# A change to a kernel

A Trainium2 kernel in raw Bass for eight cores. Each change is traced through the code before it is run; then its result is given, and at the end why.

## The kernel

This version passes the check below. Parts that the changes do not touch are left out, as marked.

~~~python
# ... lines 1 to 4 stand in the diff
F32R = mybir.dt.float32r
BF16 = mybir.dt.bfloat16
ALU = mybir.AluOpType
ACT = mybir.ActivationFunctionType
AX_X = mybir.AxisListType.X
P = 128
CORES = 8
L, D = 512, 256
NT = L // P
KT = D // P
HALF = L // 2
ORDER, HID = 2, 64
NFFT = 2 * L
# ... lines 18 to 23 left out
NH, DH = 8, 32
HT = P // DH
CAP = 15.0
DEN_EPS, RMS_EPS = 5e-5, 1e-6
V1 = DH + 1
HV = NH * V1
GV = HT * V1
PAIRS = (NT - 1) * NT // 2
NEN = PAIRS + (NT - 1) + NT
NEG = -1e30
FF = 1024
# ... lines 35 to 51 stand in the diff
FF_AHEAD = 4
def second_folds(j, cs):
    return ((cs + j) % 2,) if j < FJ // 2 else (0, 1)
# ... lines 55 to 61 left out
def transform_tables():
# ... lines 63 to 76 left out
    hs = np.sin(2 * np.pi / NFFT * np.outer(m, k))
# ... lines 78 to 87 left out
def tables():
    fwd, inv, sums, diffs, fsum = transform_tables()
    line = np.linspace(0.0, 1.0, L, dtype=np.float32)
    moments = np.ones((2, FJ, P), np.float32)
    for i in range(2):
# ... lines 93 to 108 stand in the diff
    def mark(self, ins):
        self.n += 1
        ins.then_inc(self.sem, 1)
    def then(self, ins):
        self.mark(ins)
        self.eng.wait_ge(self.sem, self.n)
def decoder_layer(nc, t_in, c_in, out):
    main = ExitStack()
    with main:
        def put(stack, name, shape, dt=F32):
            return stack.enter_context(nc.sbuf_tensor(name, shape, dt))
        def sb(name, shape, dt=F32):
            return put(main, name, shape, dt)
        def sem(name):
            return main.enter_context(nc.semaphore(name))
        bank = [main.enter_context(nc.psum_tensor(f"bank{i}", [P, 512], F32)) for i in range(8)]
# ... lines 125 to 127 left out
        rb = sb("rb", [P, NT, D])
        ob = sb("ob", [P, NT, D])
        stats = sb("stats", [P, 3, NT, 6])
# ... lines 131 to 137 stand in the diff
        ones = sb("ones", [P, P])
        awake = sb("awake", [P, L], BF16)
        onesrow = sb("onesrow", [NH, L])
# ... lines 141 to 151 left out
        w2n = sb("w2n", [P, FT * D])
        w1q = sb("w1q", [P, KT * FF], F32R)
        w2q = sb("w2q", [P, FT * D], F32R)
# ... lines 155 to 157 left out
        ctx = sb("ctx", [P, NT, D])
        k_t = sb("k_t", [P, KT, L])
        cv = sb("cv", [P, NT, NH, V1])
# ... lines 161 to 168 stand in the diff
        fw2 = put(pa, "fw2", [P, D])
        fb2 = put(pa, "fb2", [P, ORDER, D])
# ... lines 171 to 200 left out
        pb = ExitStack()
        qn = put(pb, "qn", [P, NT, D])
# ... lines 203 to 213 stand in the diff
        mx = put(pb, "mx", [NH, L])
# ... lines 215 to 226 stand in the diff
        ng = put(pb, "ng", [P, NT, NH, DH])
        hout = put(pb, "hout", [P, NT, NH, DH])
        tiny = put(pb, "tiny", [P, 8, NT, NH])
        pb.close()
        pc = ExitStack()
        x3 = put(pc, "x3", [P, NT, D])
# ... lines 233 to 235 left out
        ffh = put(pc, "ffh", [P, 4, HALF], F32R)
        ffl = put(pc, "ffl", [P, 4, HALF], F32R)
        pc.close()
        own_v, own_p = sem("own_v"), sem("own_p")
# ... lines 240 to 247 stand in the diff
        s_kvp, s_kvt = sem("s_kvp"), sem("s_kvt")
        s_feat, s_silu, s_fold = sem("s_feat"), sem("s_silu"), sem("s_fold")
        s_midp, s_mid, s_fs, s_fsa, s_fsv, s_filt, s_filta = (sem(n) for n in (
# ... lines 251 to 257 left out
        s_unf, s_gm, s_gmp, s_vsum, s_v1 = sem("s_unf"), sem("s_gm"), sem("s_gmp"), sem("s_vsum"), sem("s_v1")
        s_g2p, s_g2 = sem("s_g2p"), sem("s_g2")
        s_minus, s_eo, s_v2, s_v2p, s_op, s_res = (sem(n) for n in ("s_minus", "s_eo", "s_v2", "s_v2p", "s_op", "s_res"))
# ... lines 261 to 289 stand in the diff
            for i in range(2):
                sp.dma_start(res[:, 2 * i:2 * i + 2], x[i]).then_inc(s_ldx[i], 16)
            sp.dma_start(sums[:], c_in["sums"]).then_inc(s_ldsum, 16)
            sp.dma_start(diffs[:], c_in["diffs"]).then_inc(s_lddif, 16)
            for o in range(ORDER):
                rows = slice(o * HID, (o + 1) * HID)
# ... lines 296 to 302 left out
            sp.dma_start(w2n[:].rearrange("p (f n) -> p f n", f=FT),
                         t_in["w2_t"].rearrange("(f p) n -> p f n", p=P)).then_inc(s_w2, 16)
            sp.dma_start(wout[:], t_in["w_out_t"].rearrange("(k p) n -> p k n", p=P)).then_inc(s_wout, 16)
            sp.dma_start(wg[:], t_in["gate_t"].rearrange("(k p) n -> p k n", p=P)).then_inc(s_gate, 16)
# ... lines 307 to 313 stand in the diff
            sp.dma_start(b1c[:], t_in["b1"].rearrange("(f p) -> p f", p=P),
                         allow_slow_non_contiguous=True).then_inc(s_late, 16)
# ... lines 316 to 320 left out
        def _(pool):
# ... lines 322 to 327 left out
            for n, value in enumerate((1.0, -1.0)):
                own.then(pool.memset(sign[:, n:n + 1], value))
# ... lines 330 to 335 stand in the diff
            def inverse_root(n, i, two):
                pool.wait_ge(s_var, n)
                pool.tensor_tensor(rstd[:, i, two], var[:, i, two], half[:, 0:len(range(NT)[two])], ALU.pow).then_inc(s_rstd, 1)
# ... lines 339 to 368 left out
            n, to = conv_tokens(2), gated_tokens(2)
            own.then(pool.tensor_tensor(ypm[:, 1, :, n], eo[:, 0, :, n], eo[:, 1, :, n], ALU.subtract))
            pool.tensor_tensor(v2[:, :, to], ypm[:, 1, :, n], g2[:, :, to], ALU.mult).then_inc(s_v2p, 1)
# ... lines 372 to 385 stand in the diff
                i0 = c * (c + 1) // 2
                w = en[:, i0:i0 + c + 1].unsqueeze(3).to_broadcast([P, c + 1, NH, V1])
                pool.tensor_tensor(vs[:, i0:i0 + c + 1], cv[:, 0:c + 1], w, ALU.mult).then_inc(s_vs, 1)
            weighted(0)
# ... lines 390 to 408 stand in the diff
            residual_bias(1)
        @block.scalar
        def _(act):
# ... lines 412 to 478 left out
            def take_off(i, wn, wq):
                act.wait_ge(s_qc, i + 1)
                act.activation(wq[:], wn[:], ACT.Identity, bias=rounder[:]).then_inc(s_quant, 1)
# ... lines 482 to 491 left out
            act.activation(kvt[:], bank[3][0:2 * NH, :], ACT.Identity, bias=gb[:, 0:1]).then_inc(s_kvt, 1)
            for i in range(2):
                act.wait_ge(s_qtp, 2 * i + 1)
# ... lines 495 to 570 stand in the diff
                    upper(1)
                f, b = n % FT, FF_BANKS[n % 4]
                act.wait_ge(s_fp, n + 1)
# ... lines 574 to 581 stand in the diff
            def stay_awake(n, where):
                for _ in range(n):
                    pe.matmul(bank[where][:], awake[:, 0:P], awake[:], start=True, stop=True)
# ... lines 585 to 615 left out
            def filters(i, banks):
                for n in range(2 * i, 2 * i + 2):
                    for o, where in enumerate(banks):
                        rows = slice(o * HID, (o + 1) * HID)
# ... lines 620 to 764 left out
            for i in range(2):
                pe.wait_ge(s_qt, i + 1)
                pe.wait_ge(s_qtv, i + 1)
# ... lines 768 to 852 stand in the diff
                    for k in range(KT):
# ... lines 854 to 894 stand in the diff
                    for n in tiles:
                        i, f = n // FT, n % FT
                        two = slice(i * HALF, (i + 1) * HALF)
# ... lines 898 to 906 left out
            def project(n):
                i, f = n // FT, n % FT
                pe.wait_ge(s_fr, n + 1)
                for a in range(2):
# ... lines 911 to 928 stand in the diff
                if n == FT - 3:
                    tokens_up(1)
# ... lines 931 to 940 left out
        def _(dve):
# ... lines 942 to 1120 left out
            normalise(4, 1, res2, qn, s_qn, slice(0, NT, 3))
            for i in range(2):
# ... lines 1123 to 1185 stand in the diff
                own.mark(dve.scalar_tensor_tensor(d2[:, two], den[:, two], RMS_EPS, den[:, two], ALU.mult, ALU.mult))
            def squares_summed(t):
                dve.wait_ge(s_sq, t + 1)
                own.mark(dve.tensor_reduce(ms[:, t:t + 1], sq[:, t:t + 1], AX_X, ALU.add))
# ... lines 1190 to 1202 stand in the diff
            def lower(i):
                two = slice(i * HALF, (i + 1) * HALF)
# ... lines 1205 to 1208 left out
            def hidden_lower(n0, n1):
                for n in range(n0, n1):
                    dve.wait_ge(s_fr, n + 1)
                    dve.tensor_tensor(ffl[:, n % 4], ff[:, n % 4], ffh[:, n % 4].bitcast(F32), ALU.subtract).then_inc(s_fl, 1)
            def result(tiles):
                i = tiles.start // 2
# ... lines 1215 to 1265 stand in the diff
            hidden_lower(3, FT)
            lower(1)
# ... lines 1268 to 1272 left out
def kernel(x, ctx_1024, L0_attn_W_in, L0_attn_W_out, L0_attn_f_w1, L0_attn_f_b1, L0_attn_f_w2, L0_attn_f_b2,
# ... lines 1274 to 1277 left out
    x, ctx = lay(x), lay(ctx_1024)
# ... lines 1279 to 1289 left out
    dram = lambda name, a, kind="ExternalInput": nc.dram_tensor(name, a.shape, mybir.dt.from_np(a.dtype), kind=kind).ap()
    t_in = {n: dram(f"in_{n}_dram", a) for n, a in per_core[0].items()}
    c_in = {n: dram(f"table_{n}_dram", a) for n, a in consts.items()}
# ... lines 1293 to 1298 left out
~~~

## The check

Each version is built for the chip and then run in the instruction-level simulator with its race detector on. The run must end, and the outputs must be finite and agree with the reference within bounds. A version can fail by a data race, a semaphore race, a deadlock, NaN or inf, wrong values, a read of memory that it has not written, or a refusal by the build. The simulator fills memory that was never written with NaN and refuses most reads of bytes that still belong to an earlier tile.

## Change 1, to the kernel above

~~~diff
--- before.py
+++ after.py
@@ -1,4 +1,5 @@
 from contextlib import ExitStack
+import math
 import numpy as np
 from concourse import mybir
 F32 = mybir.dt.float32
@@ -35,17 +36,17 @@
 FT = FF // P
 Q_EPS = 1e-5
 ROUND = 1.5 * 2.0**23
-X3_BANKS = ((4, 5), (6, 2))
+X3_BANKS = ((5, 2), (6, 4))
 TWINS = NH // 2
 DECAYS = 2 * TWINS
-DECAY_BANKS = tuple((3, 7, 6)[n % 3] for n in range(DECAYS))
-EXPONENT_MASKED = (1, 2, 5, 6)
+DECAY_BANKS = tuple((3, 7)[n % 2] for n in range(DECAYS))
+SCORE_BANKS = (0, 1, 4, 5, 2, 4, 5, 2)
+VALUE_BANKS = (0, 1, 6, 4)
+OUT_BANKS = (5, 2)
 BOUND = 1e30
 UNFOLDED = (1, 2, 0, 3)
 PROJECTED_BANKS = (0, 1, 2, 6)
-SCORE_BANKS = (0, 1, 4, 5)
-VECTOR_SCORES = (0, 1, 6, 7)
-SCALAR_SCORES = (2, 3, 4, 5)
+TAKEN = 4
 FF_STEPS = 2 * FT
 FF_BANKS = (0, 1, 3, 7)
 RESULTS = (slice(0, 2), slice(2, 3), slice(3, 4))
@@ -93,16 +94,18 @@
         m = np.arange(i * P, (i + 1) * P)
         moments[0, 2 * i], moments[0, 2 * i + 1] = line[m], line[np.where(m, L - m, HALF)]
     s, t = np.arange(P)[:, None], np.arange(P)[None, :]
-    mask = np.tile(np.where(s <= t, 0.0, NEG), (1, 2)).astype(np.float32)
-    causal = (s <= t).astype(np.float32)
+    mask = np.where(s <= t, 0.0, NEG).astype(np.float32)
     head = np.arange(P)[:, None] // DH == np.arange(GV)[None, :] // V1
     heads = (head / np.sqrt(DH)).astype(np.float32)
     pick = np.zeros((P, NH, 2), np.float32)
     for h in range(NH):
         for c in range(2):
             pick[2 * DH * c + h, h, c], pick[2 * DH * c + DH + h, h, c] = 1.0, 1.0
+    spread = np.zeros((NH, KT, P), np.float32)
+    for h in range(NH):
+        spread[h, h // HT, h % HT * DH:(h % HT + 1) * DH] = 1.0
     return {"fwd": fwd, "inv": inv, "sums": sums, "diffs": diffs, "fsum": fsum, "moments": moments,
-            "mask": mask, "causal": causal, "heads": heads, "pick": pick}
+            "mask": mask, "spread": spread, "heads": heads, "pick": pick}
 class Own:
     def __init__(self, eng, sem):
         self.eng, self.sem, self.n = eng, sem, 0
@@ -131,7 +134,8 @@
         mv = sb("mv", [P, 3, NT, 2])
         var = sb("var", [P, 3, NT])
         rstd = sb("rstd", [P, 3, NT])
-        half = sb("half", [P, NT])
+        half = sb("half", [P, 2 * NH])
+        shift = sb("shift", [P, 2])
         rounder = sb("rounder", [P, 1])
         ident = sb("ident", [P, P])
         identb = sb("identb", [P, P], BF16)
@@ -161,8 +165,8 @@
         mx2 = sb("mx2", [P, L], F32R)
         pick = sb("pick", [P, NH, 2], F32R)
         aw2 = sb("aw2", [P, 2, P], F32R)
-        mask = sb("mask", [P, HALF], BF16)
-        causal = sb("causal", [P, P])
+        mask = sb("mask", [P, P], BF16)
+        spread = sb("spread", [NH, KT, P])
         heads = sb("heads", [P, GV])
         pa = ExitStack()
         fspec = put(pa, "fspec", [P, FC])
@@ -203,11 +207,9 @@
         q_t = put(pb, "q_t", [P, KT, L])
         th = put(pb, "th", [P, NT, 2 * NH])
         pre = put(pb, "pre", [P, NT, 2 * NH])
-        fabs = put(pb, "fabs", [P, NT, NH])
         fexp = put(pb, "fexp", [P, NT, NH])
         fln = put(pb, "fln", [P, NT, NH])
         fone = put(pb, "fone", [P, NT, NH])
-        fmin = put(pb, "fmin", [P, NT, NH])
         lsg = put(pb, "lsg", [P, NT, NH])
         lf = put(pb, "lf", [NH, L])
         aw = put(pb, "aw", [NH, L])
@@ -215,12 +217,12 @@
         nmx = put(pb, "nmx", [NH, NT])
         msum = put(pb, "msum", [NH, L])
         ek = put(pb, "ek", [NH, NEN, P])
-        en = put(pb, "en", [P, PAIRS + NT - 1, NH])
+        en = put(pb, "en", [P, PAIRS, NH])
         floor = put(pb, "floor", [P, NT, NH])
         vs = put(pb, "vs", [P, PAIRS, NH, V1])
         bd = put(pb, "bd", [P, KT, NT - 1, GV])
-        inter = put(pb, "inter", [P, NT - 1, NH, V1])
-        sc = put(pb, "sc", [P, NH, L])
+        q_s = put(pb, "q_s", [P, KT, NT - 1, P])
+        edec = put(pb, "edec", [P, DECAYS, L])
         pmat = put(pb, "pmat", [P, NH, L])
         num = put(pb, "num", [P, NT, NH, V1])
         sq = put(pb, "sq", [P, NT, NH, DH])
@@ -240,8 +242,8 @@
         s_ldx = [sem(f"s_ldx{i}") for i in range(2)]
         s_ldf, s_ldsum, s_lddif, s_ldw2, s_win, s_fwd, s_inv, s_wout = (sem(n) for n in (
             "s_ldf", "s_ldsum", "s_lddif", "s_ldw2", "s_win", "s_fwd", "s_inv", "s_wout"))
-        s_ctx, s_keys, s_gate, s_w1, s_w2, s_late, s_causal, s_cast, s_out = (sem(n) for n in (
-            "s_ctx", "s_keys", "s_gate", "s_w1", "s_w2", "s_late", "s_causal", "s_cast", "s_out"))
+        s_ctx, s_keys, s_gate, s_w1, s_w2, s_late, s_spread, s_cast, s_out = (sem(n) for n in (
+            "s_ctx", "s_keys", "s_gate", "s_w1", "s_w2", "s_late", "s_spread", "s_cast", "s_out"))
         s_awake, s_ident, s_sign = (sem(n) for n in ("s_awake", "s_ident", "s_sign"))
         s_ldb2, s_ldfs, s_fb0, s_fixed, s_biased = (sem(n) for n in ("s_ldb2", "s_ldfs", "s_fb0", "s_fixed", "s_biased"))
         s_wkv, s_gain, s_floor = sem("s_wkv"), sem("s_gain"), sem("s_floor")
@@ -261,29 +263,23 @@
         s_gathered = sem("s_gathered")
         s_qs, s_qp, s_qr, s_qa, s_qc, s_quant = (sem(n) for n in ("s_qs", "s_qp", "s_qr", "s_qa", "s_qc", "s_quant"))
         s_qn, s_qtp, s_qt, s_qtv, s_gp, s_th = (sem(n) for n in ("s_qn", "s_qtp", "s_qt", "s_qtv", "s_gp", "s_th"))
-        s_fabs, s_fexp, s_fln, s_gi, s_lsg, s_rowi, s_rowf = (sem(n) for n in (
-            "s_fabs", "s_fexp", "s_fln", "s_gi", "s_lsg", "s_rowi", "s_rowf"))
-        s_sc, s_sca, s_scv, s_aw, s_awh, s_mx, s_ms, s_split, s_aw0 = (sem(n) for n in (
-            "s_sc", "s_sca", "s_scv", "s_aw", "s_awh", "s_mx", "s_ms", "s_split", "s_aw0"))
-        s_ek, s_ent, s_en, s_vs, s_st, s_bd, s_ip, s_in = (sem(n) for n in (
-            "s_ek", "s_ent", "s_en", "s_vs", "s_st", "s_bd", "s_ip", "s_in"))
-        s_dx, s_ed, s_pm, s_pv, s_num, s_numa, s_sq, s_ng = (sem(n) for n in (
-            "s_dx", "s_ed", "s_pm", "s_pv", "s_num", "s_numa", "s_sq", "s_ng"))
-        s_rms, s_rln, s_rf, s_rb = sem("s_rms"), sem("s_rln"), sem("s_rf"), sem("s_rb")
+        s_rf, s_u, s_fln, s_gi, s_lsg, s_rowi, s_rowf = (sem(n) for n in (
+            "s_rf", "s_u", "s_fln", "s_gi", "s_lsg", "s_rowi", "s_rowf"))
+        s_sc, s_aw, s_awh, s_awl, s_mxs, s_mx, s_ms = (sem(n) for n in ("s_sc", "s_aw", "s_awh", "s_awl", "s_mxs", "s_mx", "s_ms"))
+        s_ek, s_qk, s_fl2, s_ent, s_en, s_vs, s_st, s_bd, s_qb, s_qs2 = (sem(n) for n in (
+            "s_ek", "s_qk", "s_fl2", "s_ent", "s_en", "s_vs", "s_st", "s_bd", "s_qb", "s_qs2"))
+        s_dx, s_ed, s_pm, s_pv, s_num, s_sq, s_ng = (sem(n) for n in (
+            "s_dx", "s_ed", "s_pm", "s_pv", "s_num", "s_sq", "s_ng"))
+        s_rms, s_root, s_rb = sem("s_rms"), sem("s_root"), sem("s_rb")
         s_x3, s_xp, s_xh, s_xl, s_fp, s_fr, s_fl, s_fo, s_ob = (sem(n) for n in (
             "s_x3", "s_xp", "s_xh", "s_xl", "s_fp", "s_fr", "s_fl", "s_fo", "s_ob"))
         block = main.enter_context(nc.Block())
         def wait_weighed(eng, n):
             eng.wait_ge(s_pm, n + 1)
-        def wait_scored(eng, h):
-            if h in VECTOR_SCORES:
-                eng.wait_ge(s_scv, VECTOR_SCORES.index(h) + 1)
-            else:
-                eng.wait_ge(s_sca, SCALAR_SCORES.index(h) + 1)
         def weighed(n):
-            i, h = n // TWINS, 2 * (n % TWINS)
-            two, hs = slice(i * HALF, (i + 1) * HALF), slice(h, h + 2)
-            return pmat[:, hs, two], sc[:, hs, two], bank[DECAY_BANKS[n]][:].rearrange("p (h t) -> p h t", h=2)
+            i, h = n // TWINS, n % TWINS
+            pair = lambda tile: tile.rearrange("p (h t) -> p h t", h=2)
+            return pmat[:, h::HT, i * HALF:(i + 1) * HALF], pair(edec[:, n]), pair(bank[SCORE_BANKS[n]][:])
         @block.sync
         def _(sp):
             x = t_in["x"].rearrange("(i t p) d -> i p t d", i=2, p=P)
@@ -307,7 +303,7 @@
             sp.dma_start(gb[:], t_in["gate_b"].unsqueeze(1), allow_slow_non_contiguous=True).then_inc(s_gate, 16)
             sp.dma_start(k_t[:], t_in["ctx_t"].rearrange("(k p) t -> p k t", p=P)).then_inc(s_keys, 16)
             sp.dma_start(ctx[:], t_in["ctx"].rearrange("(t p) d -> p t d", p=P)).then_inc(s_ctx, 16)
-            sp.dma_start(causal[:], c_in["causal"]).then_inc(s_causal, 16)
+            sp.dma_start(spread[:], c_in["spread"]).then_inc(s_spread, 16)
             sp.dma_start(heads[:], c_in["heads"]).then_inc(s_late, 16)
             sp.dma_start(gain[:], t_in["norm_w"].partition_broadcast(P)).then_inc(s_late, 16)
             sp.dma_start(b2c[:], t_in["b2"].partition_broadcast(P)).then_inc(s_late, 16)
@@ -330,6 +326,8 @@
             own.then(pool.memset(sign[0:1, 0:2], 0.0))
             for n, value in enumerate((1.0, -1.0, 1.0)):
                 own.mark(pool.memset(sign[0:1, 2 + n:3 + n], value))
+            pool.memset(shift[:, 0:1], -CAP)
+            pool.memset(shift[:, 1:2], -0.5 * math.log(DH))
             pool.wait_ge(own_p, own.n)
             pool.memset(rounder[:], -ROUND).then_inc(s_sign, 1)
             pool.memset(ones[:], 1.0)
@@ -372,14 +370,18 @@
             inverse_root(3, 1, slice(1, 3))
             inverse_root(4, 1, slice(0, NT, 3))
             pool.wait_ge(s_ctx, 16)
+            pool.wait_ge(s_qn, NT)
             pool.tensor_copy(cv[:, :, :, 0:DH], ctx[:].rearrange("p t (h e) -> p t h e", h=NH))
             pool.wait_ge(s_late, 64)
             pool.tensor_scalar(gain1[:], gain[:], 1.0, None, ALU.add).then_inc(s_gain, 1)
             pool.wait_ge(s_gain, 1)
-            pool.wait_ge(s_awh, 1)
-            pool.tensor_tensor(aw2[DH:DH + NH], aw[:].rearrange("h (i c s) -> h i c s", i=2, c=2)[:, :, 0],
-                               aw2[0:NH].bitcast(F32), ALU.subtract).then_inc(s_aw0, 1)
-            pool.wait_ge(s_split, 2)
+            def row_lowers(i):
+                pool.wait_ge(s_awh, 2 * i + 1)
+                pool.tensor_tensor(aw2[DH:DH + NH, i], aw[:, i * HALF:i * HALF + P], aw2[0:NH, i].bitcast(F32),
+                                   ALU.subtract).then_inc(s_awl, 1)
+            row_lowers(0)
+            row_lowers(1)
+            pool.wait_ge(s_mxs, 2)
             pool.tensor_tensor(msum[:], lf[:], mx[:], ALU.add).then_inc(s_ms, 1)
             pool.wait_ge(s_en, 1)
             def weighted(c):
@@ -390,19 +392,22 @@
             weighted(1)
             weighted(2)
             def gained(t):
-                if t == 0:
-                    pool.wait_ge(s_numa, 1)
-                else:
-                    pool.wait_ge(s_num, t)
+                pool.wait_ge(s_num, t + 1)
                 pool.tensor_tensor(ng[:, t], num[:, t, :, 0:DH], gain1[:].rearrange("p (h e) -> p h e", h=NH), ALU.mult).then_inc(s_ng, 1)
+            def norm_roots(i):
+                two = slice(2 * i, 2 * i + 2)
+                pool.wait_ge(s_rms, i + 1)
+                pool.tensor_tensor(tiny[:, 7, two], tiny[:, 4, two], half[:].rearrange("p (t h) -> p t h", t=2), ALU.pow).then_inc(s_root, 1)
             def residual_bias(i):
                 two = slice(2 * i, 2 * i + 2)
                 pool.tensor_tensor(rb[:, two], res3[:, two], b2c[:].unsqueeze(1).to_broadcast([P, 2, D]), ALU.add).then_inc(s_rb, 1)
             gained(0)
             gained(1)
+            norm_roots(0)
             inverse_root(5, 2, slice(0, 2))
             gained(2)
             gained(3)
+            norm_roots(1)
             inverse_root(6, 2, slice(2, 4))
             pool.wait_ge(s_xl, 2 * KT)
             residual_bias(0)
@@ -495,76 +500,71 @@
                 act.activation(q_t[:, 0, i * HALF:(i + 1) * HALF], bank[(6, 4)[i]][:, i * HALF:(i + 1) * HALF], ACT.Copy).then_inc(s_qt, 1)
             act.wait_ge(s_gp, 1)
             act.activation(th[:], bank[3][:, 0:NT * 2 * NH].rearrange("p (c n) -> p c n", c=NT), ACT.Exp, scale=2.0 / CAP).then_inc(s_th, 1)
-            act.wait_ge(s_fabs, 1)
-            act.activation(fexp[:], fabs[:], ACT.Exp, scale=-1.0).then_inc(s_fexp, 1)
-            act.wait_ge(s_fexp, 1)
+            def take_off_part(n):
+                cols = slice(n * FT * D // TAKEN, (n + 1) * FT * D // TAKEN)
+                act.wait_ge(s_qc, 2)
+                return act.activation(w2q[:, cols], w2n[:, cols], ACT.Identity, bias=rounder[:])
+            act.wait_ge(s_rf, 1)
+            act.activation(fexp[:], th[:, :, NH:2 * NH], ACT.Exp, scale=2.0 * CAP, bias=shift[:, 0:1]).then_inc(s_u, 1)
+            act.wait_ge(s_u, 1)
             act.activation(fln[:], fexp[:], ACT.Ln, bias=ones[:, 0:1]).then_inc(s_fln, 1)
-            def scores(h):
-                act.wait_ge(s_sc, h + 1)
-                act.activation(sc[:, h], bank[SCORE_BANKS[h % HT]][:], ACT.Copy, scale=float(DH) ** -0.5).then_inc(s_sca, 1)
-            scores(2)
-            act.wait_ge(s_aw, 1)
-            for c in range(2):
-                act.activation(aw2[2 * DH * c:2 * DH * c + NH],
-                               aw[:].rearrange("h (i c s) -> h i c s", i=2, c=2)[:, :, c], ACT.Copy).then_inc(s_awh, 1)
-            scores(3)
-            scores(4)
-            scores(5)
+            take_off_part(0)
+            take_off_part(1)
+            def row_uppers(i):
+                act.wait_ge(s_aw, i + 1)
+                two = aw[:, i * HALF:(i + 1) * HALF].rearrange("h (c s) -> h c s", c=2)
+                for c in range(2):
+                    act.activation(aw2[2 * DH * c:2 * DH * c + NH, i], two[:, c], ACT.Copy).then_inc(s_awh, 1)
+            def decays(n):
+                act.wait_ge(s_dx, n + 1)
+                act.activation(edec[:, n], bank[DECAY_BANKS[n]][:], ACT.Exp, bias=shift[:, 1:2]).then_inc(s_ed, 1)
+            def query_rows(c):
+                return act.activation(ek[:, PAIRS + c - 1], mx[:, c * P:(c + 1) * P], ACT.Exp, scale=-1.0,
+                                      bias=mx[:, c * P - 1:c * P])
+            row_uppers(0)
+            act.wait_ge(s_mxs, 1)
+            query_rows(1).then_inc(s_qk, 1)
+            decays(0)
+            row_uppers(1)
+            decays(1)
+            decays(2)
             act.wait_ge(s_mx, 1)
             for c in range(NT - 1):
                 i0 = c * (c + 1) // 2
                 last = act.activation(ek[:, i0:i0 + c + 1].rearrange("h c s -> h (c s)"), aw[:, 0:(c + 1) * P], ACT.Exp,
                                       bias=nmx[:, c:c + 1])
             last.then_inc(s_ek, 1)
-            def decays(n):
-                act.wait_ge(s_dx, n + 1)
-                act.activation(bank[DECAY_BANKS[n]][:], bank[DECAY_BANKS[n]][:], ACT.Exp).then_inc(s_ed, 1)
-            decays(0)
-            decays(1)
+            decays(3)
             act.wait_ge(s_ent, 1)
-            act.activation(en[:, 0:PAIRS], bank[2][:, 0:PAIRS * NH].rearrange("p (n r) -> p n r", r=NH), ACT.Copy).then_inc(s_en, 1)
-            decays(2)
-            decays(3)
-            for c in range(1, NT):
-                act.activation(ek[:, PAIRS + c - 1], mx[:, c * P:(c + 1) * P], ACT.Exp, scale=-1.0,
-                               bias=mx[:, c * P - 1:c * P])
+            act.activation(en[:], bank[6][:, 0:PAIRS * NH].rearrange("p (n r) -> p n r", r=NH), ACT.Copy).then_inc(s_en, 1)
+            decays(4)
+            query_rows(2)
+            query_rows(3).then_inc(s_qk, 1)
             act.wait_ge(s_ms, 1)
             act.activation(ek[:, PAIRS + NT - 1:NEN].rearrange("h c s -> h (c s)"), msum[:], ACT.Exp,
-                           scale=-1.0).then_inc(s_ek, 1)
-            decays(4)
+                           scale=-1.0).then_inc(s_fl2, 1)
+            decays(5)
+            def numerators(c):
+                act.wait_ge(s_pv, c + 1)
+                source = bank[VALUE_BANKS[c]][:, 0:HV].rearrange("p (h e) -> p h e", h=NH)
+                act.activation(num[:, c], source, ACT.Copy).then_inc(s_num, 1)
+                act.activation(sq[:, c], source[:, :, 0:DH], ACT.Square).then_inc(s_sq, 1)
+            numerators(0)
+            decays(6)
             act.wait_ge(s_ent, 2)
-            act.activation(en[:, PAIRS:], bank[2][:, PAIRS * NH:(PAIRS + NT - 1) * NH].rearrange("p (n r) -> p n r", r=NH),
-                           ACT.Copy).then_inc(s_en, 1)
-            act.activation(floor[:], bank[2][:, (PAIRS + NT - 1) * NH:NEN * NH].rearrange("p (n r) -> p n r", r=NH),
-                           ACT.Copy, bias=DEN_EPS).then_inc(s_floor, 1)
-            decays(5)
-            def squares(n, tiles):
-                if n:
-                    act.wait_ge(s_num, n)
-                return act.activation(sq[:, tiles], num[:, tiles, :, 0:DH], ACT.Square)
-            act.wait_ge(s_pv, 1)
-            act.activation(num[:, 0], bank[4][:, 0:HV].rearrange("p (h e) -> p h e", h=NH), ACT.Copy).then_inc(s_numa, 1)
-            act.wait_ge(s_numa, 1)
-            squares(0, slice(0, 1)).then_inc(s_sq, 1)
-            def guess(i):
-                two = slice(2 * i, 2 * i + 2)
-                act.wait_ge(s_rms, i + 1)
-                act.activation(tiny[:, 5, two], tiny[:, 4, two], ACT.Ln).then_inc(s_rln, 1)
-                act.wait_ge(s_rln, i + 1)
-                act.activation(tiny[:, 6, two], tiny[:, 5, two], ACT.Exp, scale=-0.5).then_inc(s_rf, 1)
-            squares(1, slice(1, 2)).then_inc(s_sq, 1)
-            decays(6)
-            guess(0)
+            act.activation(floor[:], bank[6][:, 0:NT * NH].rearrange("p (n r) -> p n r", r=NH), ACT.Copy, bias=DEN_EPS).then_inc(s_floor, 1)
             decays(7)
+            numerators(1)
+            take_off_part(2)
+            take_off_part(3).then_inc(s_quant, 1)
             def upper(i):
                 two = slice(i * HALF, (i + 1) * HALF)
                 for k in range(KT):
                     act.wait_ge(s_xp, 2 * i + k + 1)
                     act.activation(x3h[:, k, two], bank[X3_BANKS[i][k]][:, two], ACT.Copy).then_inc(s_xh, 1)
-            take_off(1, w2n, w2q)
+            numerators(2)
+            numerators(3)
             upper(0)
-            squares(2, slice(2, 3)).then_inc(s_sq, 1)
-            squares(3, slice(3, 4)).then_inc(s_sq, 1)
             act.wait_ge(s_late, 64)
             for n in range(FF_STEPS):
                 if n == FT:
@@ -574,8 +574,6 @@
                 if n >= 4:
                     act.wait_ge(s_fo, n - 3)
                 act.activation(ffh[:, n % 4], bank[b][:, 0:HALF], ACT.Relu, bias=b1c[:, f:f + 1])
-                if n == 1:
-                    guess(1)
                 act.activation(ff[:, n % 4], bank[b][:, 0:HALF], ACT.Relu, bias=b1c[:, f:f + 1]).then_inc(s_fr, 1)
         @block.tensor
         def _(pe):
@@ -768,85 +766,58 @@
                 for c in range(2 * i, 2 * i + 2):
                     last = gates(c)
             last.then_inc(s_gp, 1)
-            def scores(*pair):
-                for h in pair:
-                    if h - HT in VECTOR_SCORES:
-                        pe.wait_ge(s_scv, VECTOR_SCORES.index(h - HT) + 1)
-                    elif h >= HT:
-                        pe.wait_ge(s_sca, SCALAR_SCORES.index(h - HT) + 1)
-                for c in range(NT):
-                    t = slice(c * P, (c + 1) * P)
-                    for h in pair:
-                        rows, k = slice(h % HT * DH, (h % HT + 1) * DH), h // HT
-                        last = pe.matmul(bank[SCORE_BANKS[h % HT]][:, t], k_t[rows, k, t], q_t[rows, k, t], start=True, stop=True,
-                                         tile_position=(rows.start, 0))
-                        if c == NT - 1:
-                            last.then_inc(s_sc, 1)
-            def rows(src, where):
-                for c in range(NT):
-                    last = pe.transpose(bank[where][0:NH, c * P:(c + 1) * P], src[:, c], ident[:])
-                return last
-            pe.wait_ge(s_res, NT)
-            scores(0, 1)
-            stay_awake(1, 7)
-            pe.wait_ge(s_gi, 1)
-            rows(pre[:, :, 0:NH], 6).then_inc(s_rowi, 1)
-            stay_awake(1, 7)
-            pe.wait_ge(s_lsg, 1)
-            rows(lsg[:], 2).then_inc(s_rowf, 1)
-            stay_awake(4, 7)
-            scores(2, 3)
-            stay_awake(3, 7)
-            scores(4, 5)
-            stay_awake(3, 7)
-            scores(6, 7)
+            def scores(n):
+                i, h, where = n // TWINS, n % TWINS, SCORE_BANKS[n]
+                rows = slice(h * DH, (h + 1) * DH)
+                for c in range(2):
+                    t = slice(i * HALF + c * P, i * HALF + (c + 1) * P)
+                    for k in range(KT):
+                        last = pe.matmul(bank[where][:, (2 * k + c) * P:(2 * k + c + 1) * P], k_t[rows, k, t], q_t[rows, k, t],
+                                         start=True, stop=True, tile_position=(rows.start, 0))
+                last.then_inc(s_sc, 1)
+            def rows(src, where, c):
+                return pe.transpose(bank[where][0:NH, c * P:(c + 1) * P], src[:, c], ident[:])
             def decay(n):
-                i = n // TWINS
-                if n >= 3:
-                    wait_weighed(pe, n - 3)
-                if n == 0:
-                    pe.wait_ge(s_aw0, 1)
-                    pe.wait_ge(s_split, 2)
+                i, h, where = n // TWINS, n % TWINS, bank[DECAY_BANKS[n]]
+                if n >= 2:
+                    pe.wait_ge(s_ed, n - 1)
+                pe.wait_ge(s_awl, i + 1)
+                pe.wait_ge(s_mxs, i + 1)
+                pe.matmul(where[:], identb[:], mask[:].unsqueeze(1).to_broadcast([P, 4, P]), start=True, stop=False,
+                          skip_group_check=True)
+                pe.matmul(where[:], aw2[:, i], pick[:, h::HT].unsqueeze(3).to_broadcast([P, 2, 2, P]), start=False, stop=False,
+                          skip_group_check=True)
                 for e in range(2):
-                    h, out_ = 2 * (n % TWINS) + e, bank[DECAY_BANKS[n]][:, e * HALF:(e + 1) * HALF]
-                    if n in EXPONENT_MASKED:
-                        pe.matmul(out_, identb[:], mask[:], start=True, stop=False, skip_group_check=True)
-                    pe.matmul(out_, aw2[:, i], pick[:, h].unsqueeze(2).to_broadcast([P, 2, P]), start=n not in EXPONENT_MASKED, stop=False,
-                              skip_group_check=True)
-                    last = pe.matmul(out_, pick[:, h, 0:1].to_broadcast([P, P]), mx2[:, i * HALF:(i + 1) * HALF], start=False, stop=True,
-                                     skip_group_check=True)
+                    last = pe.matmul(where[:, e * HALF:(e + 1) * HALF], pick[:, h + e * HT, 0:1].to_broadcast([P, P]),
+                                     mx2[:, i * HALF:(i + 1) * HALF], start=False, stop=True, skip_group_check=True)
                 last.then_inc(s_dx, 1)
-            def remainders(n0, n1):
-                for n in range(n0, n1):
-                    last = pe.transpose(bank[2][:, n * NH:(n + 1) * NH], ek[:, n], ident[0:NH, 0:NH])
-                last.then_inc(s_ent, 1)
-            def states(i):
+            def query_decays(where, at, c0, c1):
                 for k in range(KT):
-                    for c in ((0,), (1, 2))[i]:
-                        for j in range(c + 1):
-                            last = pe.matmul(bank[k][:, c * GV:(c + 1) * GV], ctx[:, j, k * P:(k + 1) * P],
-                                             vs[:, c * (c + 1) // 2 + j].rearrange("p h e -> p (h e)")[:, k * GV:(k + 1) * GV],
-                                             start=(j == 0), stop=(j == c))
-                    last.then_inc(s_st, 1)
-            def query_states(i):
+                    to = at + k * (c1 - c0) * P
+                    last = pe.matmul(bank[where][:, to:to + (c1 - c0) * P], spread[:, k],
+                                     ek[:, PAIRS + c0 - 1:PAIRS + c1 - 1].rearrange("h c s -> h (c s)"), start=True, stop=True)
+                last.then_inc(s_qb, 1)
+            def states(k, where, cs, at):
+                for c in cs:
+                    for j in range(c + 1):
+                        to = at + (c - cs[0]) * GV
+                        last = pe.matmul(bank[where][:, to:to + GV], ctx[:, j, k * P:(k + 1) * P],
+                                         vs[:, c * (c + 1) // 2 + j].rearrange("p h e -> p (h e)")[:, k * GV:(k + 1) * GV],
+                                         start=(j == 0), stop=(j == c))
+                last.then_inc(s_st, 1)
+            def values(c):
+                for n in range(TWINS):
+                    wait_weighed(pe, TWINS * (c // 2) + n)
+                    for h in (n, n + HT):
+                        last = pe.matmul(bank[VALUE_BANKS[c]][:, h * V1:(h + 1) * V1], pmat[:, h, c * P:(c + 1) * P], cv[:, c, h],
+                                         start=(h == 0), stop=(c == 0), skip_group_check=True)
+                if c == 0:
+                    last.then_inc(s_pv, 1)
+            def from_states(c):
                 for k in range(KT):
-                    pe.wait_ge(s_bd, KT * i + k + 1)
-                    for c in ((1,), (2, 3))[i]:
-                        last = pe.matmul(bank[k][:, (c - 1) * GV:c * GV], q_t[:, k, c * P:(c + 1) * P], bd[:, k, c - 1],
-                                         start=True, stop=True)
-                    last.then_inc(s_ip, 1)
-            def values(c, hs=range(NH)):
-                if c == 2 and hs[0] == 0:
-                    wait_weighed(pe, TWINS + 1)
-                if c == 3 and hs[0] == 0:
-                    pe.wait_ge(s_floor, 1)
-                for h in hs:
-                    if h % 2 == 0:
-                        wait_weighed(pe, TWINS * (c // 2) + h // 2)
-                    last = pe.matmul(bank[(4, 5, 6, 2)[c]][:, h * V1:(h + 1) * V1], pmat[:, h, c * P:(c + 1) * P], cv[:, c, h],
-                                     start=True, stop=True)
-                if h == NH - 1:
-                    last.then_inc(s_pv, 1)
+                    last = pe.matmul(bank[VALUE_BANKS[c]][:, k * GV:(k + 1) * GV], q_s[:, k, c - 1], bd[:, k, c - 1],
+                                     start=False, stop=True, skip_group_check=True)
+                last.then_inc(s_pv, 1)
             def tokens_up(i):
                 for t in range(2 * i, 2 * i + 2):
                     pe.wait_ge(s_x3, t + 1)
@@ -854,41 +825,86 @@
                         last = pe.transpose(bank[X3_BANKS[i][k]][:, t * P:(t + 1) * P], x3[:, t, k * P:(k + 1) * P], ident[:])
                         if t % 2 == 1:
                             last.then_inc(s_xp, 1)
-            pe.wait_ge(s_rowf, 1)
-            pe.wait_ge(s_aw, 1)
-            stay_awake(10, 2)
+            pe.wait_ge(s_res, NT)
+            scores(0)
+            stay_awake(1, 7)
+            pe.wait_ge(s_gi, 1)
+            for c in range(NT):
+                last = rows(pre[:, :, 0:NH], 6, c)
+            last.then_inc(s_rowi, 1)
+            pe.wait_ge(s_lsg, 1)
+            for c in range(NT):
+                last = rows(lsg[:], 2, c)
+                if c % 2:
+                    last.then_inc(s_rowf, 1)
+            scores(1)
+            scores(2)
+            scores(3)
+            stay_awake(3, 7)
             pe.wait_ge(s_cast, 32)
             decay(0)
             decay(1)
-            pe.wait_ge(s_ek, 1)
-            remainders(0, PAIRS)
+            pe.wait_ge(s_aw, 2)
+            pe.wait_ge(s_spread, 16)
+            pe.wait_ge(s_qk, 1)
+            query_decays(6, 0, 1, 2)
+            scores(4)
             decay(2)
             decay(3)
+            pe.wait_ge(s_ek, 1)
+            pe.wait_ge(s_qs2, 1)
+            for n in range(PAIRS):
+                last = pe.transpose(bank[6][:, n * NH:(n + 1) * NH], ek[:, n], ident[0:NH, 0:NH])
+            last.then_inc(s_ent, 1)
+            decay(4)
             pe.wait_ge(s_ctx, 16)
-            pe.wait_ge(s_sca, len(SCALAR_SCORES))
-            pe.wait_ge(s_scv, len(VECTOR_SCORES))
+            values(0)
+            decay(5)
+            wait_weighed(pe, 2)
+            scores(5)
+            wait_weighed(pe, 3)
+            scores(6)
             pe.wait_ge(s_vs, 1)
-            first, second = range(HT), range(HT, NH)
-            states(0)
-            values(0, first)
-            decay(4)
-            values(1, first)
-            query_states(0)
-            pe.wait_ge(s_ek, 2)
-            remainders(PAIRS, NEN)
-            values(0, second)
-            decay(5)
-            values(1, second)
+            pe.wait_ge(s_en, 1)
+            for k in range(KT):
+                states(k, 6, (0,), k * GV)
+            values(1)
             decay(6)
+            pe.wait_ge(s_bd, KT)
+            from_states(1)
             decay(7)
+            pe.wait_ge(s_fl2, 1)
+            for n in range(NT):
+                last = pe.transpose(bank[6][:, n * NH:(n + 1) * NH], ek[:, PAIRS + NT - 1 + n], ident[0:NH, 0:NH])
+            last.then_inc(s_ent, 1)
+            wait_weighed(pe, 4)
+            scores(7)
+            pe.wait_ge(s_ed, 7)
+            pe.wait_ge(s_qk, 2)
+            query_decays(3, 0, 2, 4)
+            pe.wait_ge(s_floor, 1)
+            values(2)
             pe.wait_ge(s_vs, 3)
-            pe.wait_ge(s_in, KT)
-            states(1)
-            values(2, first)
-            values(3, first)
-            query_states(1)
-            values(2, second)
-            values(3, second)
+            pe.wait_ge(s_ed, 8)
+            states(0, 7, (1, 2), 0)
+            wait_weighed(pe, 5)
+            values(3)
+            pe.wait_ge(s_qs2, 2)
+            states(1, 3, (1, 2), 0)
+            pe.wait_ge(s_bd, 2 * KT)
+            from_states(2)
+            from_states(3)
+            def tokens_up(i):
+                if i == 0:
+                    wait_weighed(pe, DECAYS - 1)
+                else:
+                    pe.wait_ge(s_sq, NT)
+                for t in range(2 * i, 2 * i + 2):
+                    pe.wait_ge(s_x3, t + 1)
+                    for k in range(KT):
+                        last = pe.transpose(bank[X3_BANKS[i][k]][:, t * P:(t + 1) * P], x3[:, t, k * P:(k + 1) * P], ident[:])
+                        if t % 2 == 1:
+                            last.then_inc(s_xp, 1)
             tokens_up(0)
             def hidden(*tiles):
                 for a, part_ in enumerate((x3h, x3l)):
@@ -911,18 +927,19 @@
                     if a == 1:
                         pe.wait_ge(s_fl, n + 1)
                     for t in range(2):
-                        last = pe.matmul(bank[4 + i][:, t * D:(t + 1) * D], (ffh, ffl)[a][:, n % 4, t * P:(t + 1) * P],
+                        last = pe.matmul(bank[OUT_BANKS[i]][:, t * D:(t + 1) * D], (ffh, ffl)[a][:, n % 4, t * P:(t + 1) * P],
                                          w2q[:, f * D:(f + 1) * D], start=(f == 0 and a == 0 and t == 0),
                                          stop=(f == FT - 1 and a == 1), skip_group_check=True)
                 last.then_inc(s_fo, 1)
             pe.wait_ge(s_quant, 2)
-            pe.wait_ge(s_in, 2 * KT)
+            pe.wait_ge(s_sq, 2)
             hidden(0, 1)
             hidden(2)
             hidden(3)
             for n in range(FF_AHEAD, FT):
                 hidden(n)
                 if n < FT - 2:
+                    pe.wait_ge(s_sq, NT - 1)
                     stay_awake((2, 3)[n - FF_AHEAD], 6)
                 project(n - FF_AHEAD)
             for n in range(FT - FF_AHEAD, FT):
@@ -1123,63 +1140,54 @@
                 dve.wait_ge(s_qtp, 2 * i + 2)
                 dve.tensor_copy(q_t[:, 1, i * HALF:(i + 1) * HALF], bank[(7, 5)[i]][:, i * HALF:(i + 1) * HALF]).then_inc(s_qtv, 1)
             clip(1, w2n)
-            def scores(h):
-                dve.wait_ge(s_sc, h + 1)
-                dve.scalar_tensor_tensor(sc[:, h].rearrange("p (c t) -> p c t", c=NT),
-                                         bank[SCORE_BANKS[h % HT]][:].rearrange("p (c t) -> p c t", c=NT), float(DH) ** -0.5,
-                                         causal[:].unsqueeze(1).to_broadcast([P, NT, P]), ALU.mult, ALU.mult).then_inc(s_scv, 1)
-            dve.wait_ge(s_causal, 16)
             dve.wait_ge(s_th, 1)
             own.then(dve.tensor_scalar(th[:], th[:], BOUND, 1.0, ALU.min, ALU.add))
-            own.then(dve.reciprocal(th[:], th[:]))
-            dve.tensor_scalar(pre[:], th[:], -2.0 * CAP, CAP, ALU.mult, ALU.add).then_inc(s_gi, 1)
-            dve.wait_ge(s_gi, 1)
-            pref = pre[:, :, NH:2 * NH]
-            dve.scalar_tensor_tensor(fabs[:], pref, -1.0, pref, ALU.mult, ALU.max).then_inc(s_fabs, 1)
-            own.mark(dve.tensor_scalar(fmin[:], pref, 0.0, None, ALU.min))
-            scores(0)
-            dve.wait_ge(s_fexp, 1)
+            dve.reciprocal(th[:, :, NH:2 * NH], th[:, :, NH:2 * NH]).then_inc(s_rf, 1)
+            own.then(dve.reciprocal(th[:, :, 0:NH], th[:, :, 0:NH]))
+            dve.tensor_scalar(pre[:, :, 0:NH], th[:, :, 0:NH], -2.0 * CAP, CAP, ALU.mult, ALU.add).then_inc(s_gi, 1)
+            dve.wait_ge(s_u, 1)
             own.then(dve.tensor_scalar(fone[:], fexp[:], 1.0, None, ALU.add))
-            own.mark(dve.scalar_tensor_tensor(fone[:], fone[:], -1.0, fexp[:], ALU.add, ALU.subtract))
+            own.then(dve.scalar_tensor_tensor(fone[:], fone[:], -1.0, fexp[:], ALU.add, ALU.subtract))
+            own.then(dve.scalar_tensor_tensor(fone[:], fexp[:], 1.0, fone[:], ALU.is_lt, ALU.mult))
             dve.wait_ge(s_fln, 1)
-            own.then(dve.tensor_tensor(fmin[:], fmin[:], fln[:], ALU.subtract))
-            dve.tensor_tensor(lsg[:], fmin[:], fone[:], ALU.add).then_inc(s_lsg, 1)
-            scores(1)
-            dve.wait_ge(s_rowf, 1)
-            own.then(dve.tensor_tensor_scan(lf[:], onesrow[:], bank[2][0:NH, :], 0.0, ALU.mult, ALU.add))
-            dve.wait_ge(s_rowi, 1)
-            dve.tensor_tensor(aw[:], bank[6][0:NH, :], lf[:], ALU.subtract).then_inc(s_aw, 1)
-            dve.wait_ge(s_aw, 1)
-            own.then(dve.tensor_tensor_scan(mx[:], aw[:], aw[:], -3e38, ALU.max, ALU.max))
-            own.mark(dve.tensor_scalar(mx2[0:NH], mx[:], -1.0, None, ALU.mult))
+            dve.tensor_tensor(lsg[:], fone[:], fln[:], ALU.subtract).then_inc(s_lsg, 1)
+            def scans(i):
+                two = slice(i * HALF, (i + 1) * HALF)
+                dve.wait_ge(s_rowf, i + 1)
+                own.then(dve.tensor_tensor_scan(lf[:, two], onesrow[:, two], bank[2][0:NH, two],
+                                                lf[:, HALF - 1:HALF] if i else 0.0, ALU.mult, ALU.add))
+                dve.wait_ge(s_rowi, 1)
+                dve.tensor_tensor(aw[:, two], bank[6][0:NH, two], lf[:, two], ALU.subtract).then_inc(s_aw, 1)
+                dve.wait_ge(s_aw, i + 1)
+                own.then(dve.tensor_tensor_scan(mx[:, two], aw[:, two], aw[:, two],
+                                                mx[:, HALF - 1:HALF] if i else -3e38, ALU.max, ALU.max))
+                own.mark(dve.tensor_scalar(mx2[0:NH, two], mx[:, two], -1.0, None, ALU.mult))
+                dve.wait_ge(s_awh, 2 * i + 2)
+                dve.tensor_tensor(aw2[3 * DH:3 * DH + NH, i], aw[:, i * HALF + P:(i + 1) * HALF],
+                                  aw2[2 * DH:2 * DH + NH, i].bitcast(F32), ALU.subtract)
+                dve.wait_ge(own_v, own.n)
+                dve.scalar_tensor_tensor(mx2[DH:DH + NH, two], mx[:, two], -1.0, mx2[0:NH, two].bitcast(F32), ALU.mult,
+                                         ALU.subtract).then_inc(s_mxs, 1)
+            scans(0)
+            scans(1)
             dve.tensor_scalar(nmx[:], mx[:, P - 1::P], -1.0, None, ALU.mult).then_inc(s_mx, 1)
-            dve.wait_ge(s_awh, 2)
-            dve.tensor_tensor(aw2[3 * DH:3 * DH + NH], aw[:].rearrange("h (i c s) -> h i c s", i=2, c=2)[:, :, 1],
-                              aw2[2 * DH:2 * DH + NH].bitcast(F32), ALU.subtract).then_inc(s_split, 1)
-            dve.wait_ge(own_v, own.n)
-            dve.scalar_tensor_tensor(mx2[DH:DH + NH], mx[:], -1.0, mx2[0:NH].bitcast(F32), ALU.mult,
-                                     ALU.subtract).then_inc(s_split, 1)
-            def own_heads(i):
-                cs = (slice(0, 1), slice(1, 3))[i]
+            def own_heads(cs, banks, at):
                 for k in range(KT):
-                    dve.wait_ge(s_st, KT * i + k + 1)
-                    dve.tensor_tensor(bd[:, k, cs], bank[k][:, cs.start * GV:cs.stop * GV].rearrange("p (c e) -> p c e", e=GV),
+                    dve.wait_ge(s_st, KT * min(cs.start, 1) + k + 1)
+                    here = slice(at[k], at[k] + (cs.stop - cs.start) * GV)
+                    dve.tensor_tensor(bd[:, k, cs], bank[banks[k]][:, here].rearrange("p (c e) -> p c e", e=GV),
                                       heads[:].unsqueeze(1).to_broadcast([P, cs.stop - cs.start, GV]), ALU.mult).then_inc(s_bd, 1)
-            def from_states(i):
-                cs = (slice(0, 1), slice(1, 3))[i]
+            def queries_scaled(i, where, c0, c1):
+                dve.wait_ge(s_qb, i + 1)
                 for k in range(KT):
-                    dve.wait_ge(s_ip, KT * i + k + 1)
-                    hs = slice(k * HT, (k + 1) * HT)
-                    w = en[:, PAIRS + cs.start:PAIRS + cs.stop, hs].unsqueeze(3).to_broadcast([P, cs.stop - cs.start, HT, V1])
-                    dve.tensor_tensor(inter[:, cs, hs], bank[k][:, cs.start * GV:cs.stop * GV].rearrange(
-                        "p (c h e) -> p c h e", h=HT, e=V1), w, ALU.mult).then_inc(s_in, 1)
-                dve.wait_ge(s_in, KT * (i + 1))
-            def numerators(c):
-                dve.wait_ge(s_pv, c + 1)
-                dve.tensor_tensor(num[:, c], bank[(4, 5, 6, 2)[c]][:, 0:HV].rearrange("p (h e) -> p h e", h=NH),
-                                  inter[:, c - 1], ALU.add).then_inc(s_num, 1)
+                    here = slice(k * (c1 - c0) * P, (k + 1) * (c1 - c0) * P)
+                    last = dve.tensor_tensor(q_s[:, k, c0 - 1:c1 - 1].rearrange("p c t -> p (c t)"), bank[where][:, here],
+                                             q_t[:, k, c0 * P:c1 * P], ALU.mult)
+                last.then_inc(s_qs2, 1)
             size, den, d2, ms, v, _, y, f = (tiny[:, i] for i in range(8))
             def denominators(two):
+                dve.wait_ge(s_num, two.stop)
+                dve.wait_ge(s_floor, 1)
                 total = num[:, two, :, DH]
                 own.then(dve.scalar_tensor_tensor(size[:, two], total, -1.0, total, ALU.mult, ALU.max))
                 own.then(dve.scalar_tensor_tensor(den[:, two], size[:, two], DEN_EPS, floor[:, two], ALU.add, ALU.max))
@@ -1190,13 +1198,9 @@
             def mean_squares(i, two):
                 dve.wait_ge(own_v, own.n)
                 dve.scalar_tensor_tensor(v[:, two], ms[:, two], 1.0 / DH, d2[:, two], ALU.mult, ALU.add).then_inc(s_rms, 1)
-            def refine(i, two):
-                dve.wait_ge(s_rf, i + 1)
-                own.then(dve.tensor_tensor(ms[:, two], y[:, two], y[:, two], ALU.mult))
-                own.then(dve.scalar_tensor_tensor(ms[:, two], ms[:, two], -0.5, v[:, two], ALU.mult, ALU.mult))
-                own.then(dve.scalar_tensor_tensor(f[:, two], ms[:, two], 1.5, y[:, two], ALU.add, ALU.mult))
             def add_heads(i, two):
                 dve.wait_ge(s_ng, 2 * i + 2)
+                dve.wait_ge(s_root, i + 1)
                 own.then(dve.tensor_tensor(hout[:, two], ng[:, two], f[:, two].unsqueeze(3).to_broadcast([P, 2, NH, DH]), ALU.mult))
                 own.then(dve.tensor_tensor(res3[:, two], res2[:, two], hout[:, two].rearrange("p t h e -> p t (h e)"), ALU.add))
                 token_stats(2, res3, two)
@@ -1215,51 +1219,38 @@
                 dve.wait_ge(s_rb, i + 1)
                 dve.wait_ge(s_fo, (i + 1) * FT)
                 n = slice((tiles.start - 2 * i) * D, (tiles.stop - 2 * i) * D)
-                dve.tensor_tensor(ob[:, tiles], rb[:, tiles], bank[4 + i][:, n].rearrange("p (t d) -> p t d", d=D),
+                dve.tensor_tensor(ob[:, tiles], rb[:, tiles], bank[OUT_BANKS[i]][:, n].rearrange("p (t d) -> p t d", d=D),
                                   ALU.add).then_inc(s_ob, 1)
             low, high = slice(0, 2), slice(2, 4)
             def weigh_all(n0, n1):
                 for n in range(n0, n1):
                     dve.wait_ge(s_ed, n + 1)
-                    wait_scored(dve, 2 * (n % TWINS))
-                    wait_scored(dve, 2 * (n % TWINS) + 1)
-                    to, score, decay = weighed(n)
-                    dve.scalar_tensor_tensor(to, decay, BOUND, score, ALU.min, ALU.mult).then_inc(s_pm, 1)
-            for h in VECTOR_SCORES[2:]:
-                scores(h)
-            weigh_all(0, 3)
+                    dve.wait_ge(s_sc, n + 1)
+                    to, decay, score = weighed(n)
+                    dve.tensor_tensor(to, decay, score, ALU.mult).then_inc(s_pm, 1)
+            queries_scaled(0, 6, 1, 2)
+            weigh_all(0, 4)
             dve.wait_ge(s_late, 64)
+            weigh_all(4, 5)
+            own_heads(slice(0, 1), (6, 6), (0, GV))
+            weigh_all(5, 6)
             dve.wait_ge(s_gain, 1)
-            own_heads(0)
-            weigh_all(3, 5)
-            dve.wait_ge(s_en, 2)
-            from_states(0)
-            weigh_all(5, 6)
-            numerators(1)
-            dve.wait_ge(s_num, 1)
-            dve.wait_ge(s_numa, 1)
-            dve.wait_ge(s_floor, 1)
             squares_summed(0)
+            squares_summed(1)
             denominators(low)
-            squares_summed(1)
             mean_squares(0, low)
             weigh_all(6, 7)
-            own_heads(1)
-            refine(0, low)
+            queries_scaled(1, 3, 2, 4)
             weigh_all(7, 8)
             add_heads(0, low)
-            from_states(1)
+            own_heads(slice(1, 3), (7, 3), (0, 0))
             normalise(5, 2, res3, x3, s_x3, low)
             lower(0)
-            numerators(2)
-            numerators(3)
-            dve.wait_ge(s_num, 3)
             squares_summed(2)
+            squares_summed(3)
             denominators(high)
-            squares_summed(3)
             mean_squares(1, high)
             hidden_lower(0, 1)
-            refine(1, high)
             add_heads(1, high)
             hidden_lower(1, 3)
             normalise(6, 2, res3, x3, s_x3, high)
~~~

### Trace

1. Hunks in order.
 - Constants: X3 (5,2)/(6,4); decay banks alternate 3,7; SCORE_BANKS redefined; VALUE_BANKS, OUT_BANKS new; TAKEN=4.
 - Tables: mask [128,128], `spread` replaces `causal`.
 - Buffers: `half` [P,16], `shift`, `mask`, `spread`; fabs, fmin, inter, sc go; q_s, edec come; `en` shrinks.
 - Semaphores renamed; `weighed` pairs heads h and h+4.
 - Pool: shift memsets, s_qn wait, row_lowers, norm_roots.
 - Scalar: new gate chain, decays into edec, numerators, split take-off.
 - Tensor: per-n scores, decay, query_decays, states, values plus from_states accumulated in PSUM, new waits.
 - Vector: gate chain, halved scans, own_heads, queries_scaled, weigh_all, no refine.

2. Space. Permanent: half +48, shift +8, mask -256, causal -512, spread +1024, so +312 B. Phase b: fabs/fmin -256, en -96, inter -3168, q_s +3072, sc and edec both 16384, so -448 B. Growth is small; the phase a total cannot be formed.

3. Aliasing of phase c over phase b. With 4096 B tiles, ffl covers 20480..24576. Summing qn, q_t, th, pre, fexp, fln, fone, lsg, lf, aw, mx, nmx, msum and ek puts en near 24080, floor near 24272 and vs near 24400. ffl slot 3 now touches floor and vs. floor is read in `denominators(high)`, which precedes `hidden_lower(3, FT)` on the Vector queue; vs is read by PE before hidden(0). x3h over q_t: the last q_t readers are scores(7) and queries_scaled(1), both before the transposes behind s_xp. No overlap in time.

4. Gate arithmetic. th=1/(e^{2x/15}+1), pre=15-30·th, and exp(30·th-15)=exp(-pre)=u. lsg=-ln(1+u) plus the rounding term, kept where u<1. This equals the old log-sigmoid. The two reciprocals write disjoint columns, and s_rf marks the forget half only, which is all ScalarE reads.

5. Decay. The mask matmul covers 512 columns with start=True. aw2[:, i] against pick[:, h::HT] gives column order (head, chunk, t), and mx2 subtracts the running max. Scores are laid at (2k+c)*P, the same order. exp with bias -0.5·ln 32 supplies the scale. Masked entries go to exp(-1e30)=0. The lower rows of aw2 come from Pool (s_awl) and from Vector before s_mxs; the unmarked Vector write precedes the marked one in a strict FIFO queue.

6. Does values(0) read cv before Pool writes it, now that the s_vs wait comes later? values(0) waits s_pm, hence s_ed, hence s_dx; decay(0) waited `s_awl`, which Pool raises after the cv copy. Ordered.

7. Own-engine scans: `lf[:, HALF-1:HALF]` and `mx[:, HALF-1:HALF]` were written by instructions closed with `own.then`. Two SBUF inputs in different quadrants: aw (0) and aw2[64:72] (2). Next comes mx with mx2[0:NH], second read in quadrant 0, so the hang clause on the Vector engine is not met; later ones stay in quadrant 0 too.

8. Banks between phases. scores(4) in bank 2 follows s_aw≥2, so both scans have read it. scores(5) in 4 follows s_pm≥3, scores(6) in 5 s_pm≥4, scores(7) in 2 s_pm≥5. query_decays(3) follows s_ed≥7, which is decay(6). states(0,7) follows s_ed≥8. states(1,3) follows s_qs2≥2. values(2) in 6 follows s_floor, values(3) in 4 s_pm≥6. FF banks 0,1 follow s_sq≥2, banks 3,7 follow s_bd≥4. tokens_up(1) into 6,4 waits s_sq≥4. All these turnovers close.

9. Deadlock. PE decay(2) needs s_ed≥1; ScalarE decays(0) needs s_dx 1. ek needs s_mx, which follows scans(1), which needs s_awh≥4 from row_uppers(1), after decays(0). PE waits s_ek only after decay(3). Vector's denominators(low) needs s_num 2: numerators(1) follows decays(7), which needs decay(7), needing s_ed≥6 and s_bd≥2, both earlier. scores(7) needs s_pm≥5, issued before. own_heads(1:3) needs s_st 3 and 4, after values(2) with s_pm 8, already issued. No cycle.

10. Accumulation. values(c) starts only at h=0; other heads find cleared bits and overwrite; from_states adds with start=False over the same columns. Right.

11. Within a bank: is PE still writing while a half is read? `last = rows(lsg[:], 2, c)` with `if c % 2: last.then_inc(s_rowf, 1)`. After c=1, s_rowf=1; PE goes straight on to c=2 and c=3, writing bank 2 columns 256..511 on partitions 0..7. Vector in scans(0) runs `dve.wait_ge(s_rowf, i + 1)` with i=0, so 1 suffices, and the scan reads `bank[2][0:NH, two]`, columns 0..255 on partitions 0..7. Disjoint columns, same 2 KiB bank, same quadrant. Nothing orders transposes 2 and 3 against this read. The Trainium skill's PSUM page says any two engines on one bank × quadrant collide even at disjoint columns, and that guarding must be by bank. The old kernel raised s_rowf once after all four transposes.

12. Could an earlier Vector instruction hold the scan until c=3 is finished? Before it Vector runs only the lsg subtraction, whose s_lsg is what releases these transposes; it is then idle at the s_rowf wait. Nothing closes this.

13. Second place: `states(k, 6, (0,), k * GV)` for k=0,1. After k=0, s_st=1 and PE writes bank 6 columns 132..263, while own_heads waits s_st≥1 for k=0 and reads bank 6 columns 0..131. Vector may be late because of weigh_all(4,5), but no semaphore orders the pair. The later own_heads uses banks 7 and 3, apart.

14. Other same-bank pairs: query_decays raises s_qb once after both k; ent transposes raise once; scores(n) raise once per bank; X3 banks differ per k and half. No further case.

15. Weighing. Arithmetic, slots, waits and progress hold. The bank 2 pair comes first in the run, with Vector idle and released mid-sequence; the bank 6 pair follows. The remaining doubt is whether the detector judges PSUM by bank or by bytes, as the columns are disjoint. The forecast is a PSUM bank conflict between the PE transposes of lsg and the first scan.

Verdict before the run: it fails with a data race (chance of passing: 35 in 100).

### Result

The version failed with a data race.

~~~text
PsumBankConflict: PSUM bank conflict (core 0): DVE READ(bank2) and the earlier PE WRITE(bank2) both use PSUM bank 2, partitions 0-31, and nothing orders them: the earlier instruction is PE instruction #172 and engine DVE is only synchronized with PE instructions through #170.
Prior Instruction I-654 :  PE Matmult out=[dt.float32@bank2_set+384:[[512, 8], [1, 128]]] in=[dt.float32@ident_set:[[128, 128], [1, 128]], dt.float32@lsg_set+24:[[32, 128], [1, 8]]] start_tensor_calc=True stop_tensor_calc=True is_transpose=True tile_size=(128, 32) tile_position=(0, 0)  update:S[s_rowf]++1
Current Instruction I-1269 : DVE TensorScalarPtr wait:S[s_rowf]>=1 out=[dt.float32@lf_set:[[512, 8], [1, 256]]] in=[dt.float32@onesrow_set:[[512, 8], [1, 256]], 0, dt.float32@bank2_set:[[512, 8], [1, 256]]] op0=AluOpType.mult reverse0=False op1=AluOpType.add reverse1=False apply_transpose=False is_tensor_scalar_addr=False is_scalar_tensor_tensor=True is_tensor_tensor_scan=True negate_second_output=False  update:S[own_v]++1
~~~

## Trying a fix

Step 11 found it. PE Matmult I-654, writing bank2+384 from lsg+24, is the c=3 transpose; DVE scan I-1269 waits only for s_rowf>=1, raised after c=1. Both scans need count 2. The bank 6 pair of step 13 likewise needs s_st 2 before own_heads reads.

~~~diff
--- before.py
+++ after.py
@@ -1154,5 +1154,5 @@
             def scans(i):
                 two = slice(i * HALF, (i + 1) * HALF)
-                dve.wait_ge(s_rowf, i + 1)
+                dve.wait_ge(s_rowf, 2)
                 own.then(dve.tensor_tensor_scan(lf[:, two], onesrow[:, two], bank[2][0:NH, two],
                                                 lf[:, HALF - 1:HALF] if i else 0.0, ALU.mult, ALU.add))
@@ -1174,5 +1174,5 @@
             def own_heads(cs, banks, at):
                 for k in range(KT):
-                    dve.wait_ge(s_st, KT * min(cs.start, 1) + k + 1)
+                    dve.wait_ge(s_st, KT * min(cs.start, 1) + KT)
                     here = slice(at[k], at[k] + (cs.stop - cs.start) * GV)
                     dve.tensor_tensor(bd[:, k, cs], bank[banks[k]][:, here].rearrange("p (c e) -> p c e", e=GV),
~~~

Count 2 of s_rowf comes from the c=3 transpose, so no lsg transpose is left when a scan reads bank 2. Counts 2 and 4 of s_st close each pair of state groups. Neither wait can cycle: PE reaches the c=3 transpose without the scans, and states(1, 3) needs only s_qs2 2 and s_pm 8, raised before own_heads. The risk is a further conflict or a numeric or space fault that the first stop hid, in parts left out. Chance of passing: 80 in 100.

The patched version failed with a data race.

~~~text
RaceCondition: Serialization hazard (Pool instruction with Q7 core 0 writing SBUF partitions 32-47 then Pool instruction with Q7 core 2 writing SBUF partitions 32-47): the earlier instruction is Pool instruction #45 and engine Pool is only synchronized with Pool instructions through #44 when the current instruction issues; two Q7 cores both reading, or both writing, the same 16 SBUF partitions at the same time can corrupt data and hang the Pool engine (seen on trn2 hardware). Make the Pool engine wait for the earlier instruction's completion before it issues the current one.
Earlier instruction:
I-166 :  PL TensorTensor wait:S[s_awh]>=3 out=[dt.float32r@aw2_set+8320:[[256, 8], [1, 128]]] in=[dt.float32@aw_set+256:[[512, 8], [1, 128]], dt.float32@aw2_set+128:[[256, 8], [1, 128]]] op=AluOpType.subtract  update:S[s_awl]++1
Current instruction:
[cut]
~~~

### A second try, on top of the first

The first PSUM conflict no longer appears; a fault it hid now shows. I-166 is row_lowers(1): it waits s_awh>=3 and writes aw2 partitions 32-39, where core 0, counted from start partition 32, writes 32-47. The current instruction is cut; it is likely weighted(0), whose vs output spans 128 partitions, so core 2 writes 32-47. The msum subtraction's successor waits only for s_en, which follows s_ent, s_ek and decays(3); decay(3) asks for s_awl>=1, and only decay(4) onward asks for 2. Formerly s_aw0 was raised by one instruction that decay(0) awaited. The halved row_lowers in change 1 lost that order. Pool must await s_awl 2 before a wider write; waiting right after row_lowers(1) covers msum and every later Pool instruction. row_lowers(0) and row_lowers(1) use the same core.

~~~diff
--- before.py
+++ after.py
@@ -382,4 +382,5 @@
             row_lowers(0)
             row_lowers(1)
+            pool.wait_ge(s_awl, 2)
             pool.wait_ge(s_mxs, 2)
             pool.tensor_tensor(msum[:], lf[:], mx[:], ALU.add).then_inc(s_ms, 1)
~~~

The count 2 of s_awl is the completion of row_lowers(1), so Pool issues nothing wider while core 0 may still write partitions 32-47. The wait needs only s_awh 3, from row_uppers(1), which does not depend on later Pool work, so no cycle appears. The other printed Pool instructions start at partition 0. The remaining risk is a later fault past this stop, since numerics and later phases have not yet been shown. Chance of passing: 80 in 100.

The patched version passed the check.

The run confirms both patches together, `s_awl` and the earlier `s_rowf` and `s_st` waits, though not on a chip; no run tested the `s_st` hunk alone. The last patch cures the Pool fault. Given up: the first scan's overlap with the later transposes; bank 7's `own_heads` also waits for bank 3's states. Corrections: `states(1, 3, (1, 2), 0)` also follows `pe.wait_ge(s_vs, 3)` and `pe.wait_ge(s_ed, 8)`; `msum` uses `ALU.add`; `row_lowers(0)` also starts at partition 32.

## Why change 1 failed

The first rule is per bank and quadrant, as the Trainium skill's PSUM page states it. In the old kernel `rows(src, where)` ended all four transposes before one increment. A chip could be harmed: that page reports a collision error and wrong data for different engines at disjoint columns of one bank and quadrant, if the accesses overlap.

Cores count from the operand's start partition, so a narrow write starting at partition 32 and a full-height write reach the same partitions from different cores. Before the change, the wait for `s_en` covered this: `decay(0)` followed `s_aw0`, and `s_en` followed `decay(0)`.

The trace in hindsight. Steps 11 and 12 decided the first fault. The result settles step 15's doubt: the checker judges by bank. Step 13's second pair is real by the code though no run reported it. Step 14 holds for the printed code: no further pair of this kind appears there.

No step asked which Q7 cores write the same partitions, so the Pool fault went unseen behind the first. Step 15's statement that the waits hold is therefore false even apart from the two bank pairs; the patched version adds the missing one, `pool.wait_ge(s_awl, 2)`.

Step 7 is false in "later ones stay in quadrant 0 too": in `scans(1)` the subtraction reads `aw2[2 * DH:2 * DH + NH, i]`, quadrant 2, as its second SBUF input, the same quadrant as in `scans(0)`. Its conclusion of no hang survives for another reason: the instruction after each such subtraction writes `mx2[DH:DH + NH, two]` in quadrant 1 after an output in quadrant 3, so by the Trainium skill's VectorE page it is held until the earlier ones have finished. Step 3's byte sums rest on partly unprinted shapes.

To carry over. When one completion signal over several PSUM writes is split so that a reader starts sooner, check that no later write of the group, unless another wait orders it against the reader, falls in the same bank and quadrant the reader uses, even at disjoint columns. When a Pool instruction is split too, check that a wait or an explicit drain covers each part before another Q7 core also reads, or also writes, the same 16 SBUF partitions.
